# A change to a kernel

A Trainium2 kernel in Tile for eight cores. Each change is traced through the code before it is run; then its result is given, and at the end why.

## The inputs

From the reference program:

~~~python
kernel_name = 'mk_sandwich_d1_jaxref_r4_ddaa05'
_drawn_inputs = setup_float32
def setup_float32(seed: int=0):
    np.random.seed(seed)
    _w = jnp.asarray
    def _L0_attn_setup():
        import jax, jax.numpy as jnp
        import numpy as np
        import math
        D_MODEL = 512
        N_HEADS = 16
        D_HEAD = 128
        BATCH = 2
        SEQ = 512
        key = jax.random.key(0)
        ks = jax.random.split(key, 5)
        std = 0.02
        x = jax.random.normal(ks[0], (BATCH, SEQ, D_MODEL), dtype=jnp.float32)
        W_Q = std * jax.random.normal(ks[1], (N_HEADS, D_HEAD, D_MODEL), dtype=jnp.float32)
        W_K = std * jax.random.normal(ks[2], (N_HEADS, D_HEAD, D_MODEL), dtype=jnp.float32)
        W_V = std * jax.random.normal(ks[3], (N_HEADS, D_HEAD, D_MODEL), dtype=jnp.float32)
        W_O = std * jax.random.normal(ks[4], (N_HEADS, D_MODEL, D_HEAD), dtype=jnp.float32)
        return {'x': x, 'W_Q': W_Q, 'W_K': W_K, 'W_V': W_V, 'W_O': W_O}
    _L0_attn_in = _L0_attn_setup()
    def _L0_ffn_setup():
        import jax, jax.numpy as jnp
        import numpy as np
        D_MODEL = 512
        HIDDEN = int(2 * D_MODEL * 4 / 3)
        def ternary_quant(w):
            s = jnp.mean(jnp.abs(w))
            q = jnp.clip(jnp.round(w / s), -1.0, 1.0) * s
            return w + jax.lax.stop_gradient(q - w)
        key = jax.random.key(0)
        k0, k1, k2, k3 = jax.random.split(key, 4)
        x = jax.random.normal(k0, (4, 1024, D_MODEL), dtype=jnp.float32)
        std_in = 1.0 / np.sqrt(D_MODEL)
        std_h = 1.0 / np.sqrt(HIDDEN)
        w1 = jax.random.uniform(k1, (HIDDEN, D_MODEL), jnp.float32, -std_in, std_in)
        w3 = jax.random.uniform(k2, (HIDDEN, D_MODEL), jnp.float32, -std_in, std_in)
        w2 = jax.random.uniform(k3, (D_MODEL, HIDDEN), jnp.float32, -std_h, std_h)
        return {'x': x, 'w1': w1, 'w3': w3, 'w2': w2}
    _L0_ffn_in = _L0_ffn_setup()
    _d = {'L0_attn_x': _L0_attn_in['x'], 'L0_attn_W_Q': _L0_attn_in['W_Q'], 'L0_attn_W_K': _L0_attn_in['W_K'], 'L0_attn_W_V': _L0_attn_in['W_V'], 'L0_attn_W_O': _L0_attn_in['W_O'], 'L0_ffn_w1': _L0_ffn_in['w1'], 'L0_ffn_w3': _L0_ffn_in['w3'], 'L0_ffn_w2': _L0_ffn_in['w2']}
    _x0 = _d['L0_attn_x']
    _d['L0_attn_x'] = jax.random.normal(jax.random.fold_in(jax.random.key(0), 1), (2, 1024, 512), dtype=_x0.dtype)
    del _x0
    return _d
def setup_float32(seed=0):
    import zlib
    import numpy as np
    out = dict(_drawn_inputs(seed))
    spreads = {}
    factors = {}
    for name, (base, spread) in spreads.items():
        noise = np.random.default_rng([zlib.crc32(name.encode()), seed]).standard_normal(out[name].shape)
        drawn = base * np.exp(spread * noise) if base else spread * noise
        out[name] = jnp.asarray(drawn.astype(out[name].dtype))
    for name, factor in factors.items():
        out[name] = (out[name] * factor).astype(out[name].dtype)
    return out
def setup_inputs():
    return {k: jnp.asarray(v).astype(jnp.bfloat16) for k, v in setup_float32(0).items()}
~~~

## The kernel

This version passes the check below.

~~~python
import functools
import math
import ml_dtypes
import numpy as np
from concourse import bass, mybir
F32 = mybir.dt.float32
BF16 = mybir.dt.bfloat16
ALU = mybir.AluOpType
ACTF = mybir.ActivationFunctionType
AX = mybir.AxisListType
D = 512
S = 1024
HID = 1365
HPC = 4
GROUPS = [list(range(8))]
EPS = 1e-5
NCH = 11
RANGE_LO = 1e-20
RANGE_HI = 1e20
CHUNKS = ((0, 512), (512, 256), (768, 256))
def input_shard_spec():
    heads = (("core_b", "hbm"), None, None)
    return {
        "L0_attn_W_Q": heads,
        "L0_attn_W_K": heads,
        "L0_attn_W_V": heads,
        "L0_attn_W_O": heads,
    }
def kernel(tc, ins, outs):
    nc = tc.nc
    out = outs[0]
    x_rows = ins["L0_attn_x"][:, :, :].flatten_outer_dims()
    wq, wk, wv, wo = (ins["L0_attn_W_" + n] for n in "QKVO")
    w1, w3, w2 = ins["L0_ffn_w1"], ins["L0_ffn_w3"], ins["L0_ffn_w2"]
    scale = 1.0 / math.sqrt(128)
    cst = np.zeros((128, 288), np.float32)
    cst[:, 0:128] = np.eye(128)
    for p in range(128):
        cst[p, 128 + (p // 64) * 16 + p % 16] = 1.0
    cst[:, 160:288] = np.triu(np.ones((128, 128)))
    ctable = nc.inline_tensor(cst.astype(ml_dtypes.bfloat16))
    mtab = np.ones((8, 48), np.float32)
    mtab[7, : 1360 - 1317] = 0.0
    mtable = nc.inline_tensor(mtab)
    with (
        tc.tile_pool(name="const", bufs=1) as cp,
        tc.tile_pool(name="work", bufs=2) as wp,
        tc.tile_pool(name="work3", bufs=3) as wp3,
        tc.tile_pool(name="natp", bufs=3) as npl,
        tc.tile_pool(name="xnp", bufs=4) as xp,
        tc.tile_pool(name="small", bufs=8) as sp,
        tc.tile_pool(name="ps_s", bufs=2, space=bass.MemoryType.PSUM) as ps_s,
        tc.tile_pool(name="ps_f", bufs=1, space=bass.MemoryType.PSUM) as ps_f,
        tc.tile_pool(name="ps_z", bufs=2, space=bass.MemoryType.PSUM) as ps_z,
        tc.tile_pool(name="ps_m", bufs=3, space=bass.MemoryType.PSUM) as ps_m,
    ):
        cc_t = cp.tile([128, 288], BF16, name="cc_t")
        nc.sync.dma_start(out=cc_t[:], in_=ctable[:, :])
        ident = cc_t[:, 0:128]
        sel = cc_t[:, 128:160]
        tri = cc_t[:, 160:288]
        nat = {}
        def load_w(n, w, eng):
            tl = npl.tile([128, HPC, D], BF16, name="nat")
            eng.dma_start(out=tl[:], in_=w[:, :, :].rearrange("h e d -> e h d"))
            nat[n] = tl
        with tc.manual_schedule(engines={mybir.EngineType.SP, mybir.EngineType.Activation}):
            load_w("q", wq, nc.sync)
            pid = nc.partition_id(engines=[mybir.EngineType.SP, mybir.EngineType.Activation])
            base = nc.snap((pid // 4) * 1024)
            xt2 = [cp.tile([128, 2, D], BF16, name=f"x{t2}") for t2 in range(4)]
            def load_x(t2, eng):
                eng.dma_start(out=xt2[t2][:],
                              in_=x_rows[bass.ds(base + t2 * 256, 256), :].rearrange("(t p) d -> p t d", p=128))
            load_x(0, nc.scalar)
            load_x(1, nc.scalar)
            load_w("k", wk, nc.scalar)
            load_x(2, nc.sync)
            load_x(3, nc.sync)
            load_w("v", wv, nc.sync)
            offA = nc.snap(pid * 176)
            offB = nc.s_assert_within(nc.snap(pid * 176 + 128 - (pid // 7) * 43), 0, HID - 48)
            nA = cp.tile([128, 2, D], BF16, name="nA")
            nB = cp.tile([48, 2, D], BF16, name="nB")
            for m, w in ((0, w1), (1, w3)):
                nc.sync.dma_start(out=nA[:, m], in_=w[bass.ds(offA, 128), :])
                nc.sync.dma_start(out=nB[:, m], in_=w[bass.ds(offB, 48), :])
            n2 = cp.tile([128, 4, 176], BF16, name="n2")
            with nc.allow_non_contiguous_dma("w2 column slices"):
                nc.sync.dma_start(out=n2[:, :, 0:128], in_=w2[:, bass.ds(offA, 128)].rearrange("(k p) r -> p k r", p=128))
                nc.sync.dma_start(out=n2[:, :, 128:176], in_=w2[:, bass.ds(offB, 48)].rearrange("(k p) r -> p k r", p=128))
                maskp = cp.tile([48, 1], F32, name="maskp")
                nc.sync.dma_start(out=maskp[:], in_=mtable[bass.ds(pid, 1), :].rearrange("o p -> p o"))
                maskf = cp.tile([128, 48], F32, name="maskf")
                nc.sync.dma_start(out=maskf[:], in_=mtable[bass.ds(pid, 1), :].to_broadcast([128, 48]))
            wonat = npl.tile([128, HPC, D], BF16, name="nat")
            for h in range(HPC):
                nc.sync.dma_start(out=wonat[:, h].rearrange("p (k e) -> p k e", k=4),
                                  in_=wo[h, :, :].rearrange("(k p) e -> p k e", p=128))
            xo = []
            for c, (s0, w) in enumerate(CHUNKS):
                J = w // 128
                t_ = cp.tile([32 * J, D], BF16, name=f"xo{c}")
                for j in range(J):
                    for b in range(2):
                        q = j * 32 + b * 16
                        nc.sync.dma_start(out=t_[q:q + 16, :],
                                          in_=x_rows[bass.ds(pid * 16 + (b * 1024 + s0 + j * 128), 16), :])
                xo.append(t_)
        ones32 = cp.tile([128, 128], F32, name="ones32")
        nc.vector.memset(ones32[:], 1.0)
        mhalf = cp.tile([128, 1], F32, name="mhalf")
        nc.vector.memset(mhalf[:], -0.5)
        eps_t = cp.tile([128, 1], F32, name="eps_t")
        nc.vector.memset(eps_t[:], EPS)
        def copy(i, o, a):
            if i % 2 == 0:
                nc.vector.tensor_copy(out=o, in_=a)
            else:
                nc.scalar.copy(out=o, in_=a)
        def stats(src, n=128):
            st = sp.tile([n, 6], F32, name="st")
            nc.vector.bn_stats(out=st[:], in_=src)
            mv = sp.tile([n, 2], F32, name="mv")
            nc.vector.bn_aggr(out=mv[:], in_=st[:])
            return mv
        def rsqrt(out, var, eps, n):
            p = var.shape[0]
            nc.gpsimd.tensor_scalar(out=out, in0=var, scalar1=eps, scalar2=None, op0=ALU.add)
            nc.gpsimd.tensor_tensor(out=out, in0=out, in1=mhalf[0:p, 0:1].to_broadcast([p, n]), op=ALU.pow)
        def ln_stats(src, eps, n):
            mv = stats(src, n)
            rstd = sp.tile([n, 1], F32, name="rstd")
            rsqrt(rstd[:], mv[:, 1:2], eps, 1)
            return mv, rstd
        def ln_add(dst, src, res, eps, tmp, n, on_act=False):
            mv, rstd = ln_stats(src, eps, n)
            if on_act:
                yield
                nmr = sp.tile([n, 1], F32, name="nmr")
                nc.vector.scalar_tensor_tensor(out=nmr[:], in0=mv[:, 0:1], scalar=-1.0, in1=rstd[:], op0=ALU.mult,
                                               op1=ALU.mult)
                nc.scalar.activation(out=tmp, in_=src, func=ACTF.Identity, scale=rstd[:], bias=nmr[:])
                yield
                nc.vector.tensor_tensor(out=dst, in0=tmp, in1=res, op=ALU.add)
            else:
                nc.vector.tensor_scalar(out=tmp, in0=src, scalar1=mv[:, 0:1], scalar2=None, op0=ALU.subtract)
                yield
                nc.vector.scalar_tensor_tensor(out=dst, in0=tmp, scalar=rstd[:], in1=res, op0=ALU.mult, op1=ALU.add)
        xnT = cp.tile([128, 4, S], BF16, name="xnT")
        wT = {n: cp.tile([128, 4, D], BF16, name=f"w{n}T") for n in "qkv"}
        nc.vector.memset(wT["v"][:, 0, :], 0.0)
        def weight_T(n, who):
            for k in range(4):
                pt = ps_m.tile([128, 4, 128], BF16, name="pm")
                for h in range(HPC):
                    nc.tensor.transpose(pt[:, h], nat[n][:, h, k * 128:(k + 1) * 128], ident)
                copy(who, wT[n][:, k, :], pt[:].rearrange("p h e -> p (h e)"))
        def x_stats(t):
            mv = sp.tile([128, 2], F32, name="mvx")
            st = sp.tile([128, 6], F32, name="st")
            nc.vector.bn_stats(out=st[:], in_=xt2[t // 2][:, t % 2])
            nc.vector.bn_aggr(out=mv[:], in_=st[:])
            rstd = sp.tile([128, 1], F32, name="rstdx")
            rsqrt(rstd[:], mv[:, 1:2], EPS, 1)
            return t, mv, rstd
        def x_norm(t, mv, rstd):
            xn = xp.tile([128, D], BF16, name="xn")
            nc.vector.tensor_scalar(out=xn[:], in0=xt2[t // 2][:, t % 2], scalar1=mv[:, 0:1], scalar2=rstd[:],
                                    op0=ALU.subtract, op1=ALU.mult)
            return t, xn
        def x_T(t, xn):
            pt = ps_m.tile([128, 4, 128], BF16, name="pm")
            for k in range(4):
                nc.tensor.transpose(pt[:, k], xn[:, k * 128:(k + 1) * 128], ident)
            copy(1, xnT[:, :, t * 128:(t + 1) * 128], pt[:])
        def warm(n):
            p = ps_f.tile([128, 512], F32, name="pf")
            for i in range(n):
                nc.tensor.matmul(p[:], lhsT=wT["v"][:, 0, 0:128], rhs=wT["v"][:, 0, :], start=True, stop=True)
        qT = cp.tile([128, HPC, S], BF16, name="qT")
        kT = cp.tile([128, HPC, S], BF16, name="kT")
        v_sb = cp.tile([128, 8, HPC, 129], BF16, name="v_sb")
        nc.gpsimd.memset(v_sb[:, :, :, 128:129], 1.0)
        def project(n, s0, w, h, who):
            dst = qT if n == "q" else kT
            G = 512 // w
            p = ps_m.tile([128, G, w], F32, name="pm")
            for g in range(G):
                for k in range(4):
                    nc.tensor.matmul(p[:, g], lhsT=wT[n][:, k, (h + g) * 128:(h + g + 1) * 128],
                                     rhs=xnT[:, k, s0:s0 + w], start=(k == 0), stop=(k == 3))
            copy(who, dst[:, h:h + G, s0:s0 + w], p[:])
        def project_v(t, who):
            p = ps_m.tile([128, 4, 128], F32, name="pm")
            for k in range(4):
                nc.tensor.matmul(p[:].rearrange("p h e -> p (h e)"), lhsT=xnT[:, k, t * 128:(t + 1) * 128],
                                 rhs=wT["v"][:, k, :], start=(k == 0), stop=(k == 3))
            copy(who, v_sb[:, t, :, 0:128], p[:])
        woT = cp.tile([128, HPC, D], BF16, name="woT")
        def out_weight_T(heads):
            for h in heads:
                pt = ps_m.tile([128, 4, 128], BF16, name="pm")
                for k in range(4):
                    nc.tensor.transpose(pt[:, k], wonat[:, h, k * 128:(k + 1) * 128], ident)
                copy(0, woT[:, h, :], pt[:].rearrange("p k d -> p (k d)"))
        zT = cp.tile([128, HPC, S], BF16, name="zT")
        rl_all = cp.tile([128, 8, HPC], F32, name="rl_all")
        def attend(c):
            s0, w = CHUNKS[c]
            J = w // 128
            mb = s0 // 128
            nm = mb + J
            segs, banks, off = {}, [], 0
            order = list(range(mb)) + [mb + j for j in range(J)]
            if J == 4:
                order = list(range(mb)) + [mb, mb + 1, mb + 3, mb + 2]
            cur, used = [], 0
            for m in order:
                st = max(0, (m - mb) * 128)
                width = w - st
                if used + width > 512:
                    banks.append((cur, off, used))
                    off, cur, used = off + used, [], 0
                cur.append((m, st, used, width))
                segs[m] = (off + used, st)
                used += width
            banks.append((cur, off, used))
            total = off + used
            zn = cp.tile([128, 4, HPC, 128], BF16, name="zn")
            pTs, zs = {}, {}
            def score(h, b):
                if b == 0:
                    pTs[h] = wp.tile([128, total], BF16, name="pT")
                pT = pTs[h]
                cur, off, used = banks[b]
                sc = ps_s.tile([128, 512], F32, name="sc")
                for m, st, o, width in cur:
                    nc.tensor.matmul(sc[:, o:o + width], lhsT=kT[:, h, m * 128:(m + 1) * 128],
                                     rhs=qT[:, h, s0 + st:s0 + w], start=True, stop=True)
                nc.scalar.activation(out=pT[:, off:off + used], in_=sc[:, 0:used], func=ACTF.Exp, scale=scale)
                for m, st, o, width in cur:
                    if m >= mb:
                        d = pT[:, off + o:off + o + 128]
                        nc.vector.tensor_tensor(out=d, in0=d, in1=tri, op=ALU.mult)
            def mix(h, j):
                pT, jp, jj = pTs[h], j // 2, j % 2
                if jj == 0:
                    zs[h, jp] = ps_z.tile([128, 512], F32, name="z")
                z = zs[h, jp][:, 0:258].rearrange("p (j e) -> p j e", j=2)
                last = mb + j
                for m in range(last + 1):
                    o, st = segs[m]
                    o += j * 128 - st
                    nc.tensor.matmul(z[:, jj], lhsT=pT[:, o:o + 128], rhs=v_sb[:, m, h, :],
                                     start=(m == 0), stop=(m == last))
                if jj == 1:
                    rl = rl_all[:, mb + jp * 2:mb + jp * 2 + 2, h]
                    nc.vector.reciprocal(out=rl, in_=z[:, :, 128])
                    nc.vector.tensor_tensor(out=zn[:, jp * 2:jp * 2 + 2, h], in0=z[:, :, 0:128],
                                            in1=rl.unsqueeze(2).to_broadcast([128, 2, 128]), op=ALU.mult)
            def flip(j):
                pt = ps_m.tile([128, 4, 128], BF16, name="pm")
                for h in range(HPC):
                    nc.tensor.transpose(pt[:, h], zn[:, j, h], ident)
                copy(j, zT[:, :, s0 + j * 128:s0 + (j + 1) * 128], pt[:])
            steps = [functools.partial(score, 0, b) for b in range(len(banks))]
            for h in range(HPC):
                a = [functools.partial(score, h + 1, b) for b in range(len(banks))] if h + 1 < HPC else []
                z_ = [functools.partial(mix, h, j) for j in range(J)]
                while a or z_:
                    if a:
                        steps.append(a.pop(0))
                    if z_ and len(z_) >= len(a):
                        steps.append(z_.pop(0))
            return steps, [functools.partial(flip, j) for j in range(J)]
        cnt = cp.tile([1, 4], F32, name="cnt")
        cnt_all = cp.tile([1, 8, 4], F32, name="cnt_all")
        bad = cp.tile([1, 1], mybir.dt.int32, name="bad")
        def check_range():
            cc = hold["cc"]
            ok = cp.tile([128, 32], F32, name="ok")
            okc = sp.tile([128, 1], F32, name="okc")
            flat = rl_all[:].rearrange("p t h -> p (t h)")
            nc.vector.tensor_scalar(out=ok[:], in0=flat, scalar1=RANGE_LO, scalar2=None, op0=ALU.is_ge)
            nc.vector.scalar_tensor_tensor(out=ok[:], in0=flat, scalar=RANGE_HI, in1=ok[:], op0=ALU.is_le,
                                           op1=ALU.mult, accum_out=okc[:])
            yield
            p = ps_m.tile([1, 1], F32, name="pm")
            nc.tensor.matmul(p[:], lhsT=ones32[:, 0:1], rhs=okc[:], start=True, stop=True)
            yield
            nc.vector.tensor_copy(out=cnt[:], in_=p[:].to_broadcast([1, 4]))
            inc = cc.remote_dma_broadcast_einops(cnt_all[:], cnt[:], remote_sem=cc.sems[8], repeat="R p c -> S p R c")
            cc.wait_inc(cc.sems[8], inc, acquire=[cnt_all[:]], expected_ns=2000)
        def range_flag():
            tot = sp.tile([1, 1], F32, name="okt")
            nc.vector.tensor_reduce(out=tot[:], in_=cnt_all[:, :, 0], axis=AX.X, op=ALU.add)
            nc.vector.tensor_scalar(out=bad[:], in0=tot[:], scalar1=8.0 * 4096 - 0.5, scalar2=None, op0=ALU.is_lt)
            return nc.values_load(bad[0:1, 0:1], min_val=0, max_val=1)
        def attend_max(t):
            L = 128 * (t + 1)
            neg = wp.tile([128, 704], BF16, name="junk")[:, 0:128]
            nc.vector.tensor_tensor(out=neg, in0=ident, in1=tri, op=ALU.subtract)
            nc.vector.tensor_scalar(out=neg, in0=neg, scalar1=1e30, scalar2=None, op0=ALU.mult)
            zn = cp.tile([128, 4, HPC, 128], BF16, name="zn")[:, 0]
            for h in range(HPC):
                scs = []
                mx = sp.tile([128, 2], F32, name="mx")
                nb = sp.tile([128, 1], F32, name="nb")
                l = sp.tile([128, 2], F32, name="l2")
                nc.vector.memset(l[:], 0.0)
                n = (L + 511) // 512
                for i in range(n):
                    w = min(512, L - i * 512)
                    sc = ps_s.tile([128, 512], F32, name="sc")
                    nc.tensor.matmul(sc[:, 0:w], lhsT=qT[:, h, t * 128:(t + 1) * 128],
                                     rhs=kT[:, h, i * 512:i * 512 + w], start=True, stop=True)
                    if i == n - 1:
                        nc.vector.tensor_tensor(out=sc[:, w - 128:w], in0=sc[:, w - 128:w], in1=neg, op=ALU.add)
                    nc.vector.tensor_reduce(out=mx[:, i:i + 1], in_=sc[:, 0:w], axis=AX.X, op=ALU.max)
                    scs.append((sc, w))
                nc.vector.tensor_reduce(out=nb[:], in_=mx[:, 0:n], axis=AX.X, op=ALU.max)
                nc.vector.tensor_scalar(out=nb[:], in0=nb[:], scalar1=-scale, scalar2=None, op0=ALU.mult)
                P = wp.tile([128, S], BF16, name="pT")
                for i, (sc, w) in enumerate(scs):
                    nc.scalar.activation(out=P[:, i * 512:i * 512 + w], in_=sc[:, 0:w], func=ACTF.Exp, bias=nb[:],
                                         scale=scale, accum_out=l[:, i:i + 1])
                rl = sp.tile([128, 1], F32, name="rlm")
                nc.vector.tensor_reduce(out=rl[:], in_=l[:], axis=AX.X, op=ALU.add)
                nc.vector.reciprocal(out=rl[:], in_=rl[:])
                PT = wp.tile([128, S], BF16, name="pT")
                for m0 in range(0, t + 1, 4):
                    n = min(4, t + 1 - m0)
                    pt = ps_m.tile([128, 4, 128], BF16, name="pm")
                    for m in range(n):
                        nc.tensor.transpose(pt[:, m], P[:, (m0 + m) * 128:(m0 + m + 1) * 128], ident)
                    nc.vector.tensor_copy(out=PT[:, m0 * 128:(m0 + n) * 128], in_=pt[:, 0:n].rearrange("p m q -> p (m q)"))
                z = ps_z.tile([128, 512], F32, name="z")
                for m in range(t + 1):
                    nc.tensor.matmul(z[:, 0:128], lhsT=PT[:, m * 128:(m + 1) * 128], rhs=v_sb[:, m, h, 0:128],
                                     start=(m == 0), stop=(m == t))
                nc.vector.tensor_scalar(out=zn[:, h], in0=z[:, 0:128], scalar1=rl[:], scalar2=None, op0=ALU.mult)
            pt = ps_m.tile([128, 4, 128], BF16, name="pm")
            for h in range(HPC):
                nc.tensor.transpose(pt[:, h], zn[:, h], ident)
            nc.vector.tensor_copy(out=zT[:, :, t * 128:(t + 1) * 128], in_=pt[:])
        sends = {}
        def out_project(c, j):
            s0, w = CHUNKS[c]
            if j == 0:
                sends[c] = npl.tile([128, w // 128, D], BF16, name="nat")
            p = ps_m.tile([128, 512], F32, name="pm")
            for h in range(HPC):
                nc.tensor.matmul(p[:], lhsT=zT[:, h, s0 + j * 128:s0 + (j + 1) * 128], rhs=woT[:, h, :],
                                 start=(h == 0), stop=(h == HPC - 1))
            copy(j, sends[c][:, j], p[:])
        def trade(c):
            recv = recvs[c]
            cc = hold["cc"]
            inc = cc.remote_dma_broadcast_einops(recv[:], sends[c][:], remote_sem=cc.sems[2 + c],
                                                 rearrange="R (S a) j d -> S (R a) j d")
            cc.wait_inc(cc.sems[2 + c], inc, acquire=[recv[:]], expected_ns=2500)
            return recv
        def exchange(c):
            for j in range(CHUNKS[c][1] // 128):
                out_project(c, j)
            return trade(c)
        fw = {}
        def ffn_sums():
            nc.vector.tensor_tensor(out=n2[:, :, 128:176], in0=n2[:, :, 128:176],
                                    in1=maskf[:].unsqueeze(1).to_broadcast([128, 4, 48]), op=ALU.mult)
            asum = cp.tile([128, 4], F32, name="asum")
            asumB = cp.tile([48, 2], F32, name="asumB")
            junk = wp.tile([128, 704], BF16, name="junk")
            for m in range(2):
                nc.scalar.activation(out=junk[0:48, 0:512], in_=nB[:, m], func=ACTF.Abs, scale=maskp[:],
                                     accum_out=asumB[:, m:m + 1])
            nc.vector.tensor_reduce(out=asum[:, 0:2], in_=nA[:], axis=AX.X, op=ALU.add, apply_absolute_value=True)
            nc.scalar.activation(out=junk[:], in_=n2[:].rearrange("p k r -> p (k r)"), func=ACTF.Abs,
                                 accum_out=asum[:, 2:3])
            nc.vector.tensor_tensor(out=asum[0:48, 0:2], in0=asum[0:48, 0:2], in1=asumB[:], op=ALU.add)
            hold["asum"] = asum
        def ffn_total():
            asum = hold["asum"]
            pm = ps_m.tile([1, 3], F32, name="pm")
            nc.tensor.matmul(pm[:], lhsT=ones32[:, 0:1], rhs=asum[:, 0:3], start=True, stop=True)
            tot_mine = cp.tile([1, 4], F32, name="tot_mine")
            nc.gpsimd.memset(tot_mine[:], 0.0)
            nc.vector.tensor_copy(out=tot_mine[:, 0:3], in_=pm[:])
            cc = hold["cc"]
            inc = cc.remote_dma_broadcast_einops(tot_all[:], tot_mine[:], remote_sem=cc.sems[0], repeat="R p c -> S p R c")
            cc.wait_inc(cc.sems[0], inc, acquire=[tot_all[:]], expected_ns=2000)
        def ffn_scales():
            tot = cp.tile([1, 4], F32, name="tot")
            nc.vector.tensor_reduce(out=tot[:], in_=tot_all[:].rearrange("p r c -> p c r"), axis=AX.X, op=ALU.add)
            pm2 = ps_m.tile([128, 4], F32, name="pm")
            nc.tensor.matmul(pm2[:], lhsT=ones32[0:1, :], rhs=tot[:], start=True, stop=True)
            yield
            s_all = cp.tile([128, 3], F32, name="s_all")
            nc.vector.tensor_scalar(out=s_all[:], in0=pm2[:, 0:3], scalar1=1.0 / (HID * D), scalar2=None, op0=ALU.mult)
            inv_s = cp.tile([128, 3], F32, name="inv_s")
            nc.vector.reciprocal(out=inv_s[:], in_=s_all[:])
            inv_sB = cp.tile([48, 2], F32, name="inv_sB")
            nc.vector.tensor_scalar(out=inv_sB[:], in0=inv_s[0:48, 0:2], scalar1=maskp[:], scalar2=None, op0=ALU.mult)
            def ternarize(ap, sc):
                nc.vector.tensor_scalar(out=ap, in0=ap, scalar1=sc, scalar2=192.0, op0=ALU.mult, op1=ALU.add)
                nc.vector.tensor_scalar(out=ap, in0=ap, scalar1=191.0, scalar2=193.0, op0=ALU.max, op1=ALU.min)
            for m in range(2):
                yield
                ternarize(nA[:, m], inv_s[:, m:m + 1])
                ternarize(nB[:, m], inv_sB[:, m:m + 1])
            yield
            ternarize(n2[:], inv_s[:, 2:3])
            yield
            half_s1 = cp.tile([128, 1], F32, name="half_s1")
            nc.vector.tensor_scalar(out=half_s1[:], in0=s_all[:, 0:1], scalar1=0.5, scalar2=None, op0=ALU.mult)
            epsf = cp.tile([128, 1], F32, name="epsf")
            nc.vector.tensor_tensor(out=epsf[:], in0=inv_s[:, 0:1], in1=inv_s[:, 1:2], op=ALU.mult)
            nc.vector.tensor_tensor(out=epsf[:], in0=epsf[:], in1=inv_s[:, 2:3], op=ALU.mult)
            nc.vector.tensor_tensor(out=epsf[:], in0=epsf[:], in1=epsf[:], op=ALU.mult)
            nc.vector.tensor_scalar(out=epsf[:], in0=epsf[:], scalar1=4.0 * EPS, scalar2=None, op0=ALU.mult)
            fw.update(half_s1=half_s1, epsf=epsf)
        w13m = cp.tile([128, 2 * 4 * 176], BF16, name="w13m")
        w2mA = cp.tile([128, D], BF16, name="w2mA")
        w2mB = cp.tile([48, D], BF16, name="w2mB")
        def unbias(out, in_):
            nc.vector.tensor_scalar(out=out, in0=in_, scalar1=192.0, scalar2=None, op0=ALU.subtract)
        def ffn_flip13(m):
            pt = ps_m.tile([128, 704], BF16, name="pm")
            for k in range(4):
                nc.tensor.transpose(pt[:, k * 128:(k + 1) * 128], nA[:, m, k * 128:(k + 1) * 128], ident)
                nc.tensor.transpose(pt[:, 512 + k * 48:560 + k * 48], nB[:, m, k * 128:(k + 1) * 128], ident[0:48, 0:48])
            unbias(w13m[:, m * 512:(m + 1) * 512], pt[:, 0:512])
            unbias(w13m[:, 1024 + m * 192:1024 + (m + 1) * 192], pt[:, 512:704])
        def ffn_flip2():
            for n, lo, dst in ((128, 0, w2mA), (48, 128, w2mB)):
                pt = ps_m.tile([n, 4, 128], BF16, name="pm")
                for k in range(4):
                    nc.tensor.transpose(pt[:, k], n2[:, k, lo:lo + n], ident)
                unbias(dst[:], pt[:].rearrange("p k d -> p (k d)"))
        def ffn_gather():
            cc = hold["cc"]
            inc = cc.remote_dma_broadcast_einops(w13[:], w13m[:], remote_sem=cc.sems[1], repeat="R p f -> S p R f")
            inc += cc.remote_dma_broadcast_einops(w2a[:], w2mA[:], remote_sem=cc.sems[1],
                                                  repeat="R p d -> S p R d")
            inc += cc.remote_dma_broadcast_einops(w2b[:], w2mB[:], remote_sem=cc.sems[1],
                                                  repeat="R (i j) d -> S (R j) i d", sizes={"i": 3})
            cc.wait_inc(cc.sems[1], inc, acquire=[w13[:], w2a[:], w2b[:]], expected_ns=13000)
        w13B = cp.tile([128, 8, 3, 8, 16], BF16, name="w13B")
        def ffn_repack():
            for i in range(3):
                nc.vector.tensor_copy(
                    out=w13B[:, :, i],
                    in_=w13[:, :, 1024:1408].rearrange("p r (m i j) -> p m i r j", m=8, i=3)[:, :, i],
                )
            def w13_chunk(i, m, k):
                if i < 8:
                    o = m * 512 + k * 128
                    return w13[:, i, o:o + 128]
                return w13B[:, m * 4 + k, i - 8].rearrange("p r j -> p (r j)")
            fw.update(chunk=w13_chunk, w2a=w2a, w2b=w2b)
        kept = {}
        def ffn_pre(c, recv):
            s0, w = CHUNKS[c]
            J = w // 128
            T = 32 * J
            acc = ps_f.tile([T, 512], F32, name="pf")
            for j in range(J):
                nc.tensor.matmul(acc[j * 32:(j + 1) * 32, :], lhsT=sel, rhs=recv[:, j, :], start=True, stop=True)
            x1 = wp3.tile([T, D], F32, name="x1")
            th_t = wp.tile([128, 512], F32, name="th")
            yield from ln_add(x1[:], acc[:], xo[c][:], EPS, th_t[0:T, :], T)
            mv, rstd = ln_stats(x1[:], EPS, T)
            yield
            xn2 = wp.tile([T, D], BF16, name="xn2")
            nc.vector.tensor_scalar(out=xn2[:], in0=x1[:], scalar1=mv[:, 0:1], scalar2=rstd[:],
                                    op0=ALU.subtract, op1=ALU.mult)
            yield
            pt = ps_f.tile([128, 4, T], BF16, name="pf")
            for k in range(4):
                nc.tensor.transpose(pt[:, k], xn2[:, k * 128:(k + 1) * 128], ident[0:T, 0:T])
            xn2T = wp.tile([128, 4, T], BF16, name="xn2T")
            nc.scalar.copy(out=xn2T[:], in_=pt[:])
            kept[c] = (x1, xn2T)
        def ffn_h(c, g, grp):
            xn2T = kept[c][1]
            T = CHUNKS[c][1] // 4
            G = 512 // T
            i0 = grp * G
            n = min(G, NCH - i0)
            h1 = ps_s.tile([128, G, T], F32, name="sc")
            h3 = ps_m.tile([128, G, T], F32, name="pm")
            for m, hp in ((1, h3), (0, h1)):
                for i in range(n):
                    for k in range(4):
                        nc.tensor.matmul(hp[:, i], lhsT=fw["chunk"](i0 + i, m, k),
                                         rhs=xn2T[:, k, :], start=(k == 0), stop=(k == 3))
            th_t = wp.tile([128, 512], F32, name="th")
            th = th_t[:].rearrange("p (g t) -> p g t", t=T)[:, 0:n]
            pr_t = wp.tile([128, 512], F32, name="pr")
            pr = pr_t[:].rearrange("p (g t) -> p g t", t=T)[:, 0:n]
            nc.scalar.copy(out=pr, in_=h3[:, 0:n])
            nc.scalar.activation(out=th, in_=h1[:, 0:n], func=ACTF.Tanh, scale=fw["half_s1"][:])
            yield
            nc.vector.tensor_tensor(out=pr, in0=h1[:, 0:n], in1=pr, op=ALU.mult)
            nc.vector.scalar_tensor_tensor(out=g[:, i0:i0 + n], in0=th, scalar=1.0, in1=pr, op0=ALU.add, op1=ALU.mult)
        def ffn_y(c, g):
            T = CHUNKS[c][1] // 4
            y = ps_z.tile([T, 512], F32, name="z")
            for i in range(NCH):
                rhs = fw["w2a"][:, i, :] if i < 8 else fw["w2b"][:, i - 8, :]
                nc.tensor.matmul(y[:], lhsT=g[:, i], rhs=rhs, start=(i == 0), stop=(i == NCH - 1))
            return y
        def ffn_post(c, y, on_act=False):
            x1 = kept[c][0]
            s0, w = CHUNKS[c]
            J = w // 128
            T = 32 * J
            th_t = wp.tile([128, 512], F32, name="th")
            fin = wp.tile([T, D], BF16, name="fin")
            yield from ln_add(fin[:], y[:], x1[:], fw["epsf"][0:T, :], th_t[0:T, :], T, on_act)
            every = everys[c]
            cc = hold["cc"]
            inc = cc.remote_dma_broadcast_einops(every, fin[:], remote_sem=cc.sems[5 + c], repeat="R p f -> S p R f")
            cc.wait_inc(cc.sems[5 + c], inc, acquire=[every], expected_ns=3500)
            for j in range(J):
                for b in range(2):
                    o = s0 + j * 128
                    q = j * 32 + b * 16
                    eng = nc.sync if (j + b) % 2 == 0 or c < 2 else nc.scalar
                    eng.dma_start(out=out[b, o:o + 128, :].rearrange("(r a) d -> a r d", r=8),
                                  in_=every[q:q + 16, :, :])
        hold = {}
        def program():
            ET = mybir.EngineType
            ALL4 = {ET.PE, ET.DVE, ET.Activation, ET.Pool}
            with tc.manual_schedule(engines=ALL4):
                warm(8)
                weight_T("q", 1)
                warm(8)
                t0 = x_stats(0)
                t1 = x_stats(1)
                x_T(*x_norm(*t0))
                t2 = x_stats(2)
                x_T(*x_norm(*t1))
                weight_T("k", 1)
                project("q", 0, 256, 0, 1)
                t3 = x_stats(3)
                n2_ = x_norm(*t2)
                project("q", 0, 256, 2, 1)
                x_T(*n2_)
                project("k", 0, 256, 0, 1)
                t4 = x_stats(4)
                n3 = x_norm(*t3)
                project("k", 0, 256, 2, 1)
                x_T(*n3)
                t5 = x_stats(5)
                n4 = x_norm(*t4)
                project("q", 256, 256, 0, 1)
                project("q", 256, 256, 2, 1)
                x_T(*n4)
                t6 = x_stats(6)
                n5 = x_norm(*t5)
                t7 = x_stats(7)
                n6 = x_norm(*t6)
                n7 = x_norm(*t7)
                project("k", 256, 256, 0, 0)
                x_T(*n5)
                project("k", 256, 256, 2, 0)
                weight_T("v", 0)
                x_T(*n6)
                x_T(*n7)
                ffn_sums()
                for t in range(4):
                    project_v(t, t)
                ffn_total()
                P_ = functools.partial
                y, gens = {}, {}
                g = [wp3.tile([128, NCH, CHUNKS[c][1] // 4], BF16, name="g") for c in range(3)]
                def go(key, make=None, *a):
                    if make is not None:
                        gens[key] = make(*a)
                    next(gens[key], None)
                def pre(c, first=False):
                    go(("pre", c), *((ffn_pre, c, recvs[c]) if first else ()))
                def h_(c, grp, first=False):
                    go(("h", c, grp), *((ffn_h, c, g[c], grp) if first else ()))
                def mix_y(c):
                    y[c] = ffn_y(c, g[c])
                def post(c, first=False):
                    go(("post", c), *((ffn_post, c, y[c], c < 2) if first else ()))
                def run(steps, at):
                    for i, st in enumerate(steps):
                        st()
                        for f in at.get(i, ()):
                            f()
                proj = [P_(project, n, 512, 512, h, i) for h in range(HPC) for i, n in enumerate("qk")]
                sc_ = P_(go, "scale")
                steps, flips = attend(0)
                run(steps, {1: [proj[0]], 4: [proj[1]], 6: [P_(go, "scale", ffn_scales)], 7: [proj[2]], 9: [sc_],
                            11: [proj[3], sc_], 13: [sc_], 14: [proj[4]], 15: [sc_], 17: [P_(ffn_flip13, 0)],
                            18: [proj[5], sc_], 20: [P_(ffn_flip13, 1)], 21: [proj[6]],
                            23: [ffn_flip2, ffn_gather], 25: [proj[7]]})
                project_v(4, 0)
                out_weight_T(range(2))
                flips[0]()
                project_v(5, 1)
                flips[1]()
                out_weight_T(range(2, 4))
                flips[2]()
                flips[3]()
                project_v(6, 0)
                project_v(7, 1)
                steps, flips = attend(1)
                out0 = [P_(out_project, 0, j) for j in range(4)]
                run(steps, {1: [out0[0]], 4: [out0[1]], 7: [out0[2]], 10: [out0[3], P_(trade, 0)], 16: [ffn_repack]})
                steps, flips2 = attend(2)
                run(steps, {1: flips, 3: [P_(out_project, 1, 0), P_(out_project, 1, 1), P_(trade, 1)],
                            4: [P_(pre, 0, True)], 6: [P_(pre, 0)], 8: [P_(pre, 0)], 10: [P_(pre, 0)],
                            9: [P_(pre, 1, True)], 12: [P_(pre, 1)], 14: [P_(pre, 1)], 17: [P_(pre, 1)],
                            11: [P_(h_, 0, 0, True)], 13: [P_(h_, 0, 0), P_(h_, 0, 1, True)],
                            15: [P_(h_, 0, 1), P_(h_, 0, 2, True)], 16: [P_(h_, 0, 2)], 20: [P_(mix_y, 0)]})
                for f in flips2:
                    f()
                out_project(2, 0)
                out_project(2, 1)
                trade(2)
                h_(1, 0, True)
                h_(1, 1, True)
                h_(1, 0)
                h_(1, 1)
                post(0, True)
                pre(2, True)
                post(0)
                mix_y(1)
                pre(2)
                post(0)
                pre(2)
                post(1, True)
                pre(2)
                h_(2, 0, True)
                post(1)
                post(1)
                h_(2, 1, True)
                go("check", check_range)
                h_(2, 0)
                h_(2, 1)
                go("check")
                mix_y(2)
                go("check")
                post(2, True)
                post(2)
        def redo():
            for t in range(8):
                attend_max(t)
            for c in range(3):
                for _ in ffn_pre(c, exchange(c)):
                    pass
                g = wp3.tile([128, NCH, CHUNKS[c][1] // 4], BF16, name="g")
                for grp in range(3 if c == 0 else 2):
                    for _ in ffn_h(c, g, grp):
                        pass
                for _ in ffn_post(c, ffn_y(c, g)):
                    pass
        recvs = [cp.tile([128, w // 128, D], BF16, name=f"recv{c}") for c, (s0, w) in enumerate(CHUNKS)]
        every0 = cp.tile([128, 8, D], BF16, name="every0")
        every1 = cp.tile([128, 8, D], BF16, name="every1")
        everys = [every0[:], every1[0:64], every1[64:128]]
        tot_all = cp.tile([1, 8, 4], F32, name="tot_all")
        w13 = cp.tile([128, 8, 1408], BF16, name="w13")
        w2a = cp.tile([128, 8, D], BF16, name="w2a")
        w2b = cp.tile([128, 3, D], BF16, name="w2b")
        shared = [t[:] for t in recvs + [every0, every1, tot_all, cnt_all, w13, w2a, w2b]]
        with tc.collective(replica_groups=GROUPS, shared_outs=shared, sems=9) as cc:
            hold["cc"] = cc
            program()
        with tc.If(range_flag() > 0):
            shared = [t[:] for t in recvs + [every0, every1]]
            with tc.collective(replica_groups=GROUPS, shared_outs=shared, sems=9) as cc:
                hold["cc"] = cc
                redo()
~~~

## The check

Each version is built for the chip and then run in the instruction-level simulator with its race detector on. The run must end, and the outputs must be finite and agree with the reference within bounds. A version can fail by a data race, a semaphore race, a deadlock, NaN or inf, wrong values, a read of memory that it has not written, or a refusal by the build. The simulator fills memory that was never written with NaN and refuses most reads of bytes that still belong to an earlier tile. Tile gives a tile its slot at its first write; tiles of one tag take their slots in the order in which the code first writes them, while other ready work may be reordered; a deadlock over slots is found when the kernel is built. The race detector takes semaphore waits and drains, with what follows from them, as order. Queue order serves between TensorE's matmuls and transposes, except in the row-tile case below; on another engine it does not order a compute instruction's write after an earlier compute instruction's read, whatever the distance. It also counts as data races, when nothing orders them, two engines on one PSUM bank and 32-partition quadrant, reads included; two matmuls from different row tiles of one tiling mode into one bank and quadrant; and two Pool instructions in which different Q7 cores both read or both write the same 16 partitions, the cores being counted from each operand's start partition. A wait on an engine's compute instruction covers its earlier compute instructions. Most reads of SBUF or PSUM bytes last written under another tensor's name are refused, padding included.

## Change 1, to the kernel above

~~~diff
--- before.py
+++ after.py
@@ -227,7 +227,7 @@
                 used += width
             banks.append((cur, off, used))
             total = off + used
-            zn = cp.tile([128, 4, HPC, 128], BF16, name="zn")
+            zn = cp.tile([128, J, HPC, 128], BF16, name=f"zn{J}")
             pTs, zs = {}, {}
             def score(h, b):
                 if b == 0:
@@ -302,7 +302,7 @@
             neg = wp.tile([128, 704], BF16, name="junk")[:, 0:128]
             nc.vector.tensor_tensor(out=neg, in0=ident, in1=tri, op=ALU.subtract)
             nc.vector.tensor_scalar(out=neg, in0=neg, scalar1=1e30, scalar2=None, op0=ALU.mult)
-            zn = cp.tile([128, 4, HPC, 128], BF16, name="zn")[:, 0]
+            zn = cp.tile([128, 4, HPC, 128], BF16, name="zn4")[:, 0]
             for h in range(HPC):
                 scs = []
                 mx = sp.tile([128, 2], F32, name="mx")
@@ -597,57 +597,59 @@
                 proj = [P_(project, n, 512, 512, h, i) for h in range(HPC) for i, n in enumerate("qk")]
                 sc_ = P_(go, "scale")
                 steps, flips = attend(0)
-                run(steps, {1: [proj[0]], 4: [proj[1]], 6: [P_(go, "scale", ffn_scales)], 7: [proj[2]], 9: [sc_],
-                            11: [proj[3], sc_], 13: [sc_], 14: [proj[4]], 15: [sc_], 17: [P_(ffn_flip13, 0)],
-                            18: [proj[5], sc_], 20: [P_(ffn_flip13, 1)], 21: [proj[6]],
-                            23: [ffn_flip2, ffn_gather], 25: [proj[7]]})
-                project_v(4, 0)
-                out_weight_T(range(2))
+                run(steps, {1: [proj[0]], 4: [proj[1]], 7: [proj[2]], 10: [proj[3]], 12: [P_(go, "scale", ffn_scales)],
+                            13: [proj[4]], 14: [sc_], 16: [sc_, proj[5]], 17: [sc_], 19: [sc_, proj[6]], 20: [sc_],
+                            23: [proj[7]], 25: [P_(ffn_flip13, 0)]})
+                V = [P_(project_v, t, t) for t in range(8)]
+                V[4]()
+                ffn_flip13(1)
+                V[5]()
                 flips[0]()
-                project_v(5, 1)
-                flips[1]()
-                out_weight_T(range(2, 4))
-                flips[2]()
-                flips[3]()
-                project_v(6, 0)
-                project_v(7, 1)
-                steps, flips = attend(1)
+                steps, flips1 = attend(1)
                 out0 = [P_(out_project, 0, j) for j in range(4)]
-                run(steps, {1: [out0[0]], 4: [out0[1]], 7: [out0[2]], 10: [out0[3], P_(trade, 0)], 16: [ffn_repack]})
+                run(steps, {0: [ffn_flip2, ffn_gather], 1: [V[6]], 2: [flips[1]], 3: [V[7]], 4: [P_(out_weight_T, range(2))],
+                            6: [flips[2]], 7: [P_(out_weight_T, range(2, 4))], 8: [flips[3]], 9: [out0[0]],
+                            11: [out0[1]], 13: [out0[2]], 16: [out0[3], P_(trade, 0)]})
                 steps, flips2 = attend(2)
-                run(steps, {1: flips, 3: [P_(out_project, 1, 0), P_(out_project, 1, 1), P_(trade, 1)],
-                            4: [P_(pre, 0, True)], 6: [P_(pre, 0)], 8: [P_(pre, 0)], 10: [P_(pre, 0)],
-                            9: [P_(pre, 1, True)], 12: [P_(pre, 1)], 14: [P_(pre, 1)], 17: [P_(pre, 1)],
-                            11: [P_(h_, 0, 0, True)], 13: [P_(h_, 0, 0), P_(h_, 0, 1, True)],
-                            15: [P_(h_, 0, 1), P_(h_, 0, 2, True)], 16: [P_(h_, 0, 2)], 20: [P_(mix_y, 0)]})
-                for f in flips2:
-                    f()
+                run(steps, {1: flips1, 3: [P_(out_project, 1, 0)], 5: [P_(out_project, 1, 1), P_(trade, 1)],
+                            9: [P_(pre, 0, True)], 11: [P_(pre, 0)], 13: [P_(pre, 0)], 15: [ffn_repack],
+                            17: [P_(pre, 0)], 20: [P_(h_, 0, 0, True)], 21: [P_(pre, 1, True)], 22: [P_(h_, 0, 0)]})
+                flips2[0]()
+                flips2[1]()
                 out_project(2, 0)
                 out_project(2, 1)
                 trade(2)
+                pre(1)
+                h_(0, 1, True)
+                pre(1)
+                h_(0, 1)
+                h_(0, 2, True)
+                pre(1)
+                h_(0, 2)
+                pre(2, True)
+                mix_y(0)
+                pre(2)
                 h_(1, 0, True)
                 h_(1, 1, True)
+                pre(2)
                 h_(1, 0)
                 h_(1, 1)
                 post(0, True)
-                pre(2, True)
-                post(0)
-                mix_y(1)
-                pre(2)
-                post(0)
-                pre(2)
-                post(1, True)
                 pre(2)
                 h_(2, 0, True)
+                post(0)
+                post(0)
+                h_(2, 1, True)
+                h_(2, 0)
+                mix_y(1)
+                h_(2, 1)
+                go("check", check_range)
+                post(1, True)
+                mix_y(2)
+                go("check")
+                go("check")
                 post(1)
                 post(1)
-                h_(2, 1, True)
-                go("check", check_range)
-                h_(2, 0)
-                h_(2, 1)
-                go("check")
-                mix_y(2)
-                go("check")
                 post(2, True)
                 post(2)
         def redo():
~~~

### Trace

1. The hunks in order.
 - `attend`: `zn` becomes `[128, J, HPC, 128]` with tag `zn4` (chunk 0) or `zn2` (chunks 1 and 2), in `cp`, bufs=1.
 - `attend_max`: takes tag `zn4`.
 - `program`: `ffn_scales`, `ffn_flip13`, `ffn_flip2`, `ffn_gather`, `out_weight_T`, `project_v(4..7)` and the chunk-0 flips move later. `ffn_repack` and the pre, h, y, post and check segments are interleaved anew. Tags touched: `pm` 3, `sc` 2, `z` 2, `pf` 1, `th`/`pr`/`xn2T` 2, `nat` 3. No semaphore index changes.

2. Space, since one tag becomes two.
 - `cp` before, padded to 32 B: constants, x, nA, nB, n2, masks, xo, ones and the two scalars 18144; xnT 8192; wT 12288; qT and kT 16384; v_sb 8256; woT 4096; zT 8192; rl_all 128; zn 4096; small tiles 608; w13m 2816; w2mA and w2mB 2048; w13B 6144; recvs 8192; everys 16384; tot_all 128; w13 22528; w2a 8192; w2b 3072. Sum 149888.
 - `work`: pT 2·3840, junk 2816, xn2 2048, xn2T 2048, th 4096, pr 4096, fin 2048 = 24832. `work3`: 6144 + 8448 = 14592. nat 12288, xn 4096, small 12 tags·8·32 = 3072.
 - Total 208768, and with `zn2` at 2048 it is 210816. The Trainium skill's SBUF page gives about 208 KiB usable, 212992 B. It fits by about 2,000 B.

3. Step counts.
 - `attend(0)`: widths 512, 384, 128, 256 give 3 banks. Steps 0-2 score head 0, then 7 per head (a,z,a,z,a,z,z), then 4 mixes: 28 steps.
 - `attend(1)`: 3 banks, 3 + 3·5 + 2 = 20 steps. First mix at 3.
 - `attend(2)`: 4 banks, 4 + 3·6 + 2 = 24 steps. First mix at 6, first `zn` write at 8.
 - The largest keys, 25, 16 and 22, all fall inside, so no callback is dropped.

4. Does a later chunk overwrite `zn` before its flip? Chunk 0's `zn4` is flipped at `flips[0]()` and at `attend(1)` steps 2, 6, 8, while chunk 1 writes `zn2` from step 5. With the old single tag that would have cycled; separate tags avoid it. Chunk 1's `zn2` is flipped by `1: flips1`, ahead of chunk 2's first write at step 8. In the redo branch `zn4` was last read by `flips[3]`.

5. `ffn_scales` has five yields, so it needs six nexts: 12, 14, 16, 17, 19, 20. `nA` m=0 is ternarized at 16, m=1 at 17, n2 at 19, half_s1 and epsf at 20. `ffn_flip13(0)` at 25, `ffn_flip13(1)` after `V[4]`, then `ffn_flip2, ffn_gather` at step 0 of `attend(1)`. All three gathered sources are written first. `pm2` lives from 12 to 14 with only `proj[4]` between, so two of three `pm` slots suffice.

6. Are v, q, k, woT and zT ready at each read? `proj[7]` runs at 23 of `attend(0)`, before `attend(1)` scores. Chunk 1 mixes read v up to tile 5: `V[4]` and `V[5]` precede. `V[6]` and `V[7]` come at steps 1 and 3, before `attend(2)`. `out_weight_T` is at 4 and 7, the last chunk-0 flip at 8, and `out0[0]` at 9. `trade(0)` follows `out0[3]` in the same list at 16. Chunk 1 flips at 1, projects at 3 and 5, trades at 5. Chunk 2 flips, projects and trades after its run. Each is covered.

7. `nat` slots: q 0, k 1, v 2, wonat 0, sends0 1, sends1 2, sends2 0. `weight_T` ended long before sends0 and sends1; wonat's last read is at step 7 of `attend(1)`, before sends2 is written. No tile waits on a later instruction.

8. Generator counts.
 - `ffn_pre` has four segments. pre 0: 9, 11, 13, 17. pre 1: 21 and three calls after `trade(2)`. pre 2: four calls, the last after `post(0, True)`.
 - `ffn_h` has two segments; all seven groups get both.
 - `ffn_post` has three for chunks 0 and 1 (`on_act`), two for chunk 2; the calls match.
 - `check_range` has three; three `go` calls.
 - `ffn_repack` at 15 sets `fw["chunk"]`, `w2a` and `w2b` before `h_(0, 0, True)` at 20, and kept[0] is set at 17.

9. Could a bufs limit block an in-order queue?
 - `pf`: the acc of a pre is last read in its first segment, and the `pt` of its fourth is copied there. pre0's fourth (17) precedes pre1's first (21); pre1's fourth precedes `pre(2, True)`.
 - `th`: h00 and pre1 are live together at 21; h00 is freed at 22. Then one at a time until h10 plus h11; both finish before h20. post0's tile is first written in its second segment, so h20 plus post0 make two, and post0 is freed before h21 is written. Then h20 plus h21. Never three.
 - `sc`: h00's h1 holds one slot over the last score at step 21, which uses the other. Pairs h10/h11 and h20/h21 hold two, with no score left to issue.
 - `pr` follows the same pairs. h3 in `pm` is freed by the ACT copy in the first segment.

10. `z`: y0 is made after all mixes have ended. It lives to post0's second segment; y1 is made after post0 ends. `mix_y(2)` comes while y1 is live: two slots, two tiles. Each `mix_y` follows the second segments of all its groups, so g is complete: h02 precedes `mix_y(0)`, h10 and h11 precede `mix_y(1)`, h20 and h21 precede `mix_y(2)`.

11. `xn2T`, bufs 2: chunk 2's is written at pre2's fourth segment. Chunk 0's last read is h02's matmuls, earlier on PE. x1 and g have three slots each. The eight-deep `mv` and `rstd` tiles see few allocations between a post's segments.

12. Collectives: gather now goes before trade 0 by program order, as before; trade 1, trade 2, post 0, check, post 1, post 2 keep distinct semaphores (1, 2-4, 5-7, 8, plus 0 for totals). Is there a cross-core cycle? Every core runs the same order and each send precedes its own wait, so none. Each receive buffer is written once in `program`; `every1[0:64]` and `every1[64:128]` are disjoint. The body of the collective helper is not printed.

13. Arithmetic is unchanged: the same operands, dtypes and engines per helper, and `V` keeps the parity of `who` for tiles 4 to 7. PSUM tiles occupy their own banks, and the matmul groups inside each tile keep their order, so the `first_mm` rule on the PSUM page sees the same sequence.

14. Weighing: no fault was found. The riskiest new access is chunk 1's write to `zn` while chunk 0's flips are still pending, closed by `name=f"zn{J}"`. The residual risk is the SBUF margin of about 2 KiB. The forecast is that the version will pass.

Verdict before the run: it passes the check (chance of passing: 88 in 100).

### Result

The version passed the check.

## Why change 1 passed

A near version deadlocked:

~~~text
concourse.bass_interp.DeadlockException: Deadlock detected!
Tile zn_842 (needed by I-926, InstTensorTensor from kernel.py::260) is waiting for a slot of tag 'zn' (without tag= or offset=, a tile's tag is its name) of pool 'const' (bufs=1); all of that tag's slots are held by zn_602.
Tile pm_956 (needed by I-957, InstMatmult from kernel.py::265) is waiting for a slot of tag 'pm' (without tag= or offset=, a tile's tag is its name) of pool 'ps_m' (bufs=3); all of that tag's slots are held by pm_927, pm_939, pm_945.
If the tiles on a line above must be live at the same time, raise bufs= for their tag or give some of them another tag.
[cut]
~~~

From that version to this one:

~~~diff
--- before.py
+++ after.py
@@ -228,5 +228,5 @@
             banks.append((cur, off, used))
             total = off + used
-            zn = cp.tile([128, 4, HPC, 128], BF16, name="zn")
+            zn = cp.tile([128, J, HPC, 128], BF16, name=f"zn{J}")
             pTs, zs = {}, {}
             def score(h, b):
@@ -303,5 +303,5 @@
             nc.vector.tensor_tensor(out=neg, in0=ident, in1=tri, op=ALU.subtract)
             nc.vector.tensor_scalar(out=neg, in0=neg, scalar1=1e30, scalar2=None, op0=ALU.mult)
-            zn = cp.tile([128, 4, HPC, 128], BF16, name="zn")[:, 0]
+            zn = cp.tile([128, 4, HPC, 128], BF16, name="zn4")[:, 0]
             for h in range(HPC):
                 scs = []
~~~

The weak place is chunk 0's normalised tile. The change leaves `flips[1]`, `flips[2]` and `flips[3]` to steps 2, 6 and 8 of `attend(1)`, while `mix` for head 0, j=1 writes chunk 1's tile at step 6, ahead of that step's `flips[2]` callback. With `name=f"zn{J}"` chunk 0 holds `zn4` and chunk 1 takes `zn2`, so that write needs no release. Chunks 1 and 2 share `zn2`, but `1: flips1` comes before chunk 2's first write at step 8.

The near version kept one tag with bufs=1. Its message says I-926, a TensorTensor, waits for the slot held by zn_602. In the order written, the last reader of zn_602 is `flips[3]`. Likely I-957 is that flip's transpose, waiting for a `pm` slot, and the three `pm` holders are `flips[2]` and `out_weight_T(range(2, 4))`. Their `copy` calls go to VectorE behind I-926, under `manual_schedule`. That closes the cycle.

The rule comes from the message and the stated slot rule: a tag's tiles share its bufs. The kernel before the change also had one `zn` tag, but issued all four flips before `attend(1)`.

The trace in hindsight. Step 4 decided it, naming the wait on `zn` that the near version showed, though not the `pm` slots that close the cycle. Two counts are wrong. Step 3 says of `attend(1)` "First mix at 3": steps 0 to 2 score head 0, step 3 scores head 1, and the first mix is step 4. Step 4 says "chunk 1 writes `zn2` from step 5": the j=1 mix is step 6. Its conclusion stands, since two flips still follow that write. Step 1 is also loose in listing all of `project_v(4..7)` as moved later: `V[4]` still comes directly after `attend(0)`, and `V[5]` now comes before `flips[0]` instead of after it.

The space sum of step 2 recounts to 210816 B, and the pass settles that the kernel fits. It also settles that the slot interleavings of steps 9 to 11 do not deadlock, which is found when the kernel is built. Step 12 rested on an unprinted collective helper; `wait_inc` by default executes nothing, so it holds no engine. A run on a chip: not run.

To carry over. When reads of a bufs=1 tile are moved past the next write under the same tag, find the first write of the new tile and the last read of the old one in issue order, and check that the two have separate tags or that the read comes first.
